# A change to a kernel

A Trainium2 kernel in raw Bass. Each change is traced through the code before it is run; then its result is given, and at the end why.

## The inputs

From the reference program:

~~~python
kernel_name = 'mk_seq_postln_d4_jaxref_r8_19e0b3'
~~~

The reference program's inputs, by name, type and shape:

~~~text
L0_attn_x: float32 [16, 256, 128]
L0_attn_Wq: float32 [6, 128, 128]
L0_attn_bq: float32 [6, 128]
L0_attn_Wk: float32 [6, 128, 128]
L0_attn_bk: float32 [6, 128]
L0_attn_Wv: float32 [6, 128, 128]
L0_attn_bv: float32 [6, 128]
L0_attn_Wo: float32 [6, 128, 128]
L0_attn_bo: float32 [6, 128]
L0_attn_W1: float32 [6, 128, 512]
L0_attn_b1: float32 [6, 512]
L0_attn_W2: float32 [6, 512, 128]
L0_attn_b2: float32 [6, 128]
L0_attn_ln1_g: float32 [6, 128]
L0_attn_ln1_b: float32 [6, 128]
L0_attn_ln2_g: float32 [6, 128]
L0_attn_ln2_b: float32 [6, 128]
L0_attn_lnf_g: float32 [128]
L0_attn_lnf_b: float32 [128]
L0_ffn_shared_w1: float32 [512, 128]
L0_ffn_shared_w2: float32 [128, 512]
L0_ffn_experts_w1: float32 [8, 512, 128]
L0_ffn_experts_w2: float32 [8, 128, 512]
L0_ffn_gate_w: float32 [8, 128]
L1_attn_p20_decay_log: float32 [64]
L1_attn_p20_theta: float32 [64]
L1_attn_ctrl_W: float32 [128, 544]
L1_attn_ctrl_b: float32 [544]
L1_attn_p20c_W: float32 [128, 384]
L1_attn_qconv_w: float32 [128, 4]
L1_attn_kconv_w: float32 [128, 4]
L1_attn_vconv_w: float32 [128, 4]
L1_attn_mnorm_scale: float32 [8]
L1_attn_vnorm_scale: float32 [128]
L1_attn_ramp_logit: float32 [128]
L1_attn_out_W: float32 [256, 128]
L1_attn_out_b: float32 [128]
L1_ffn_w_gate: float32 [352, 128]
L1_ffn_w_up: float32 [352, 128]
L1_ffn_w_down: float32 [128, 352]
L2_attn_Wq: float32 [128, 128]
L2_attn_bq: float32 [128]
L2_attn_Wk: float32 [128, 32]
L2_attn_bk: float32 [32]
L2_attn_Wv: float32 [128, 32]
L2_attn_bv: float32 [32]
L2_attn_Wc: float32 [32, 64]
L2_attn_We: float32 [64, 32]
L2_attn_Wo: float32 [128, 128]
L2_attn_bo: float32 [128]
L2_attn_gamma: float32 [128]
L2_attn_beta: float32 [128]
L2_ffn_w1_w: float32 [512, 128]
L2_ffn_w1_s: float32 [512]
L2_ffn_w2_w: float32 [512, 128]
L2_ffn_w2_s: float32 [512]
L2_ffn_h1_w: float32 [512, 512]
L2_ffn_h1_s: float32 [512]
L2_ffn_h2_w: float32 [512, 512]
L2_ffn_h2_s: float32 [512]
L2_ffn_w3_w: float32 [128, 512]
L2_ffn_w3_s: float32 [128]
L3_attn_Wq: float32 [128, 128]
L3_attn_Wk: float32 [128, 128]
L3_attn_Wv: float32 [128, 128]
L3_attn_Wo: float32 [128, 128]
L3_ffn_w_freq_real: float32 [128, 128]
L3_ffn_w_freq_imag: float32 [128, 128]
L3_ffn_bias: float32 [128]
~~~

## The kernel

This version passes the check below. Parts that the changes do not touch are left out, as marked.

~~~python
import itertools
from contextlib import ExitStack
import numpy as np
import concourse.bass as bass
from concourse import mybir
ALU = mybir.AluOpType
ACT = mybir.ActivationFunctionType
AX_X = mybir.AxisListType.X
F32 = mybir.dt.float32
BF16 = mybir.dt.bfloat16
U32 = mybir.dt.uint32
P = 128
# ... lines 13 to 15 left out
GROUPS = TOKENS // GROUP
TILES = GROUP // P
# ... lines 18 to 81 left out
def _bit_rows():
    bits = ((np.arange(S)[None, :] >> np.arange(BITS)[:, None]) & 1).astype(np.float32)
    q = np.tile(bits * -FAR, (1, HEADS))
    k = np.concatenate([np.tile(bits, (1, HEADS)), -np.ones((3, HEADS * S), np.float32)])
# ... lines 86 to 88 left out
    def __init__(self, c, sb, sem, tag, rows=None, normed=None):
# ... lines 90 to 105 left out
        V = self.c.nc.vector
# ... lines 107 to 111 left out
        V = self.c.nc.vector
# ... lines 113 to 138 left out
    def __init__(self, c, sb, sem, tag, rows=None, normed=None):
# ... lines 140 to 149 left out
        V = self.c.nc.vector
# ... lines 151 to 184 left out
def encoder(c, base):
    nc = c.nc
    with ExitStack() as ctx:
        own = []
        def sem(n):
            own.append(nc.alloc_semaphore(name="enc_" + n))
            return own[-1]
# ... lines 192 to 200 left out
        cut = sb("cut", [P, JT, P], BF16)
# ... lines 202 to 230 left out
        bank = c.bank
# ... lines 232 to 308 left out
        def _(pool):
# ... lines 310 to 384 left out
            def attend(layer, last):
                for u in range(SEQS):
# ... lines 387 to 399 left out
                    elif m:
# ... lines 401 to 429 left out
        def _(pe):
# ... lines 431 to 440 left out
            def fill(layer, nxt, u, f):
# ... lines 442 to 446 left out
                elif f == 0:
# ... lines 448 to 475 left out
            def values(layer, u, T):
# ... lines 477 to 479 left out
                elif T == 2 and layer:
# ... lines 481 to 512 left out
            def up(layer, g, between=lambda f: None):
                pe.wait_ge(N1.s_done, at(layer, GROUPS, g + 1))
                for f in range(4):
                    if g:
                        pe.wait_ge(s_g, at(layer, 4 * GROUPS, 4 * (g - 1) + f + 1))
                    elif f < 3:
# ... lines 519 to 548 left out
            def attend(layer, last_layer):
                for u in range(SEQS):
                    m, odd = u // 2, u % 2
                    for T in range(HT):
# ... lines 553 to 562 left out
                        if T == 0 and not odd and m + 2 < GROUPS:
                            if m >= 2:
                                pe.wait_ge(N1.s_done, at(layer, GROUPS, m - 1))
                            elif m == 0:
# ... lines 567 to 592 left out
                        elif u:
# ... lines 594 to 619 left out
                def turn_rows(g):
                    if g == 1 and not last_layer:
                        pe.wait_ge(N1.s_done, at(layer, GROUPS, GROUPS))
                    elif g == 0:
                        pe.wait_ge(N1.s_done, at(layer, GROUPS, GROUPS - 1))
                    elif g == 6 and not last_layer:
# ... lines 626 to 858 left out
        def _(act):
# ... lines 860 to 891 left out
            def apply2(layer, g, last):
# ... lines 893 to 895 left out
                elif n >= 2:
# ... lines 897 to 977 left out
def rope_attention(c, base):
    nc = c.nc
    with ExitStack() as ctx:
        own = []
        def sem(n):
            own.append(nc.alloc_semaphore(name="rope_" + n))
            return own[-1]
# ... lines 985 to 992 left out
        cut = sb("cut", [P, JT, P], BF16)
# ... lines 994 to 1012 left out
        bank = c.bank
# ... lines 1014 to 1065 left out
        def _(pool):
# ... lines 1067 to 1107 left out
            for u in range(SEQS):
# ... lines 1109 to 1119 left out
                elif m and m + 2 < GROUPS:
# ... lines 1121 to 1123 left out
        def _(pe):
# ... lines 1125 to 1212 left out
            for u in range(SEQS):
                m, odd = u // 2, u % 2
                ahead = odd and m + AHEAD < GROUPS
                for T in range(HT):
# ... lines 1217 to 1226 left out
                    if T == 1 and not odd and m + 1 < GROUPS:
                        if m >= 2:
                            pe.wait_ge(N1.s_done, m - 1)
                        elif m:
# ... lines 1231 to 1234 left out
                    if T == 2 and u + 1 < SEQS:
# ... lines 1236 to 1240 left out
                        elif ahead:
# ... lines 1242 to 1250 left out
                    elif u:
# ... lines 1252 to 1267 left out
                    if T == 3:
                        turn_sums(u, 0)
                        if odd and m:
                            if ahead:
                                pe.wait_ge(s_part, 4 * (m + AHEAD) + 4)
                            elif u + 1 < SEQS:
# ... lines 1274 to 1412 left out
        def sem(n):
            own.append(nc.alloc_semaphore(name="fft_" + n))
            return own[-1]
# ... lines 1416 to 1421 left out
        bank = c.bank
# ... lines 1423 to 1464 left out
                        pe.wait_ge(N[g % 2].s_done, g // 2)
                    N[g % 2].turn(pe, g // 2, bank[4 + g % 2])
        @block.vector
        def _(dve):
            V = nc.vector
            dve.wait_ge(s_a, 1)
            V.tensor_copy(freq_t[:, 0, :], bank[1][:, 0:P])
            V.tensor_copy(freq_t[:, 1, :], bank[2][:, 0:P]).then_inc(s_at, 1)
            dve.wait_ge(s_m, 1)
            V.tensor_tensor(mix[:], bank[3][:, 0:P], c.ident[:], ALU.add).then_inc(s_mix, 1)
            for k in range(GROUPS + 1):
                if k < GROUPS:
                    N[k % 2].statistics(dve, k // 2)
                if k:
                    g = k - 1
                    if g >= 2:
                        dve.wait_ge(N[g % 2].s_turned, g // 2)
                    N[g % 2].apply(dve, g // 2)
        @block.scalar
        def _(act):
            A = nc.scalar
            W.wait(act)
            for k in range(GROUPS + 2):
                if k < GROUPS:
                    act.wait_ge(s_mixed, k + 1)
                    if k >= 2:
                        act.wait_ge(N[k % 2].s_rows, k // 2)
                    A.activation(y[:, k % 2], bank[k % 2], ACT.Identity, bias=W["bias"]).then_inc(s_y, 1)
                if 0 <= k - 1 < GROUPS:
                    g = k - 1
                    if g >= 2:
                        act.wait_ge(N[g % 2].s_normed, g // 2)
                    N[g % 2].move(act, g // 2, bank[2 + g % 2])
                if 0 <= k - 2 < GROUPS:
                    g = k - 2
                    act.wait_ge(N[g % 2].s_turned, g // 2 + 1)
                    A.activation(c.H[:, grp(g)], bank[4 + g % 2], ACT.Copy).then_inc(N[g % 2].s_done, 1)
    return base
EXPERTS = 8
FF = 4 * D
FC = FF // P
SLOT_T = 256
SLOT_TILES = (2 * TOKENS + EXPERTS * (SLOT_T - 1)) // SLOT_T
REGION = TOKENS + SLOT_T
SPARE_TILES = SLOT_TILES - 2 * TOKENS // SLOT_T
SLOT_ROWS = EXPERTS * REGION + SPARE_TILES * SLOT_T
ROW_W = D + 2
WEIGHTS_IN, ROWS_IN, RESULTS_IN = 4, 6, 4
DUMPS = (EXPERTS + SPARE_TILES) * SLOT_T
def experts(c, base):
    nc = c.nc
    with ExitStack() as ctx:
        own = []
        def sem(n):
            own.append(nc.alloc_semaphore(name="moe_" + n))
            return own[-1]
        def sb(n, shape, dt=F32): return ctx.enter_context(nc.sbuf_tensor("moe_" + n, shape, dt))
        W = load_stage(c, ctx, "s2")
        three = [P, TILES, EXPERTS]
        full = [P, TILES, EXPERTS, EXPERTS]
        logits, rank = sb("logits", [P, GROUPS * TILES, EXPERTS]), sb("rank", three)
        above, equal = sb("above", full), sb("equal", full)
        top = sb("top", [P, TILES])
        shifted, weight, first, second = (sb(n, [P, 2, TILES, EXPERTS]) for n in ("shifted", "weight", "first", "second"))
        chosen = sb("chosen", [P, GROUPS * TILES, EXPERTS])
        before = sb("before", [P, GROUPS * TILES + 1, EXPERTS])
        place = sb("place", three)
        mine = sb("mine", [P, 3, TILES, EXPERTS])
        total, share = sb("total", [P, TILES]), sb("share", [P, 3, TILES])
        index = sb("index", [P, GROUPS, 2, TILES], U32)
        xr = sb("xr", [P, 2, GROUPS * TILES, ROW_W])
        acc = sb("acc", [P, GROUPS, TILES, D])
        counts, tiles_of, starts = sb("counts", [P, EXPERTS]), sb("tiles_of", [P, EXPERTS]), sb("starts", [P, EXPERTS + 1])
        over, sums = sb("over", [P, EXPERTS, TOKENS // SLOT_T]), sb("sums", [P, EXPERTS + 1, EXPERTS])
        begun, begin_at = sb("begun", [P, SLOT_TILES, EXPERTS + 1]), sb("begin_at", [P, SLOT_TILES, EXPERTS + 1])
        number, origin = sb("number", [P, SLOT_TILES]), sb("origin", [P, SLOT_TILES])
        ends, expert_of, row_of = sb("ends", [P, EXPERTS], U32), sb("expert_of", [P, SLOT_TILES], U32), sb("row_of", [P, SLOT_TILES], U32)
        act_h = sb("act_h", [P, 2, FC, GROUP])
        wb, xt, xT = sb("wb", [P, WEIGHTS_IN, 2 * FC * P]), sb("xt", [P, ROWS_IN, 2, ROW_W]), sb("xT", [P, 2, SLOT_T])
        y = sb("y", [P, 3, 2, D])
# ... lines 1545 to 1550 stand in the diff
        s_w, s_x = [sem(f"weights_loaded{i}") for i in range(WEIGHTS_IN)], [sem(f"rows_loaded{i}") for i in range(ROWS_IN)]
        s_xTp, s_xT, s_up, s_act, s_y, s_yev = (sem(n) for n in ("tile_turned", "tile_moved", "up_ready", "act_ready", "y_ready", "y_moved"))
        s_ysc = [sem(f"y_scattered{i}") for i in range(3)]
        s_yin, s_both = [sem(f"y_loaded{i}") for i in range(RESULTS_IN)], sem("both_ready")
        bank = c.bank
# ... lines 1556 to 1562 stand in the diff
        y_bank = lambda t: bank[(6, 0)[t % 2]]
        turn_bank = lambda t: bank[(1, 7)[t % 2]]
        half_banks = lambda t, h: bank[2 + 2 * (t % 2) + h]
        tiles = lambda g: slice(g * TILES, (g + 1) * TILES)
        ctx.callback(nc.all_engine_barrier)
        ctx.callback(nc.clear_and_free_semaphores, own)
        block = ctx.enter_context(nc.Block())
        @block.sync
        def _(sp):
            W.start(sp)
            c.ahead["s3"].start(sp)
            spare = EXPERTS * SLOT_T
            sp.dma_start(x_slots[EXPERTS * REGION:].rearrange("(p r) w -> p (r w)", p=P),
                         c.params["moe_fill"][spare:].rearrange("(p r) w -> p (r w)", p=P)).then_inc(s_filled, 16)
            sp.wait_ge(s_table, 1)
            for e in range(EXPERTS):
                at = sp.value_load(ends[0:1, e:e + 1], min_val=0, max_val=SLOT_ROWS - SLOT_T)
                sp.dma_start(x_slots[ds(at, SLOT_T), :].rearrange("(p r) w -> p (r w)", p=P),
                             c.params["moe_fill"][e * SLOT_T:(e + 1) * SLOT_T].rearrange("(p r) w -> p (r w)", p=P)).then_inc(s_filled, 16)
            def weights(t):
                if t >= WEIGHTS_IN:
                    sp.wait_ge(s_y, t - WEIGHTS_IN + 1)
                e = sp.value_load(expert_of[0:1, t:t + 1], min_val=0, max_val=EXPERTS - 1)
                sp.dma_start(wb[:, t % WEIGHTS_IN], c.params["moe_w"][ds(e, 1)].rearrange("a p w -> p (a w)")).then_inc(s_w[t % WEIGHTS_IN], 16)
            def rows(t):
                if t >= ROWS_IN:
                    sp.wait_ge(s_ysc[(t - ROWS_IN) % 3], 32 * ((t - ROWS_IN) // 3 + 1))
                at = sp.value_load(row_of[0:1, t:t + 1], min_val=0, max_val=SLOT_ROWS - SLOT_T)
                sp.dma_start(xt[:, t % ROWS_IN].rearrange("p r w -> p (r w)"),
                             x_slots[ds(at, SLOT_T), :].rearrange("(p r) w -> p (r w)", p=P)).then_inc(s_x[t % ROWS_IN], 16)
            for t in range(WEIGHTS_IN):
                weights(t)
            sp.wait_ge(s_scattered, 16 * 2 * GROUPS * TILES)
            sp.wait_ge(s_filled, 16 * (EXPERTS + 1))
            for t in range(ROWS_IN):
                rows(t)
            for t in range(WEIGHTS_IN, SLOT_TILES):
                weights(t)
                if t + 2 < SLOT_TILES:
                    rows(t + 2)
            for i in range(3):
                sp.wait_ge(s_ysc[i], 32 * len(range(i, SLOT_TILES, 3)))
            for g in range(GROUPS):
                if g >= RESULTS_IN:
                    sp.wait_ge(s_both, g - RESULTS_IN + 1)
                sp.dma_start(yin[:, g % RESULTS_IN].rearrange("p t k d -> p t (k d)"),
                             y_rows[g * 2 * GROUP:(g + 1) * 2 * GROUP].rearrange("(t p k) d -> p t (k d)", t=TILES, k=2)).then_inc(s_yin[g % RESULTS_IN], 16)
        @block.gpsimd
        def _(pool):
            G = nc.gpsimd
            for g in range(GROUPS):
                if g == 0:
                    pool.wait_ge(s_to, 1)
                pool.wait_ge(s_xr, g + 1)
                pool.wait_ge(s_index, g + 1)
                for t in range(TILES):
                    for k in range(2):
                        G.indirect_dma_start(x_slots, bass.IndirectOffsetOnAxis(ap=index[:, g, k, t:t + 1], axis=0),
                                             xr[:, k, g * TILES + t], None).then_inc(s_scattered, 16)
            for t in range(SLOT_TILES):
                pool.wait_ge(s_yev, t + 1)
                for j in range(2):
                    G.indirect_dma_start(y_rows, bass.IndirectOffsetOnAxis(ap=xt[:, t % ROWS_IN, j, D + 1:D + 2].bitcast(U32), axis=0),
                                         y[:, t % 3, j], None).then_inc(s_ysc[t % 3], 16)
            for g in range(GROUPS):
                N.root(pool, g)
                N.centre(pool, g)
        @block.tensor
        def _(pe):
            T_ = nc.tensor
            def choose(g):
                for t in range(TILES):
                    last = T_.matmul(logit_at(g)[:, t * EXPERTS:(t + 1) * EXPERTS], c.H[:, tile_of(g, t)], W["gate"], start=True, stop=True)
                last.then_inc(s_logit, 1)
            def turn_x(g):
                if g >= 2:
                    pe.wait_ge(s_xr, g - 1)
                for t in range(TILES):
                    last = T_.transpose(bank[g % 2][:, t * P:(t + 1) * P], c.H[:, tile_of(g, t)], c.ident)
                last.then_inc(s_turned_x, 1)
            def find_place(g):
                pe.wait_ge(s_chosen, g + 1)
                if g:
                    pe.wait_ge(s_taken, g)
                T_.matmul(place_at(g), W["lower"], chosen[:, tiles(g)].rearrange("p t e -> p (t e)"), start=True, stop=False)
                T_.matmul(place_at(g), c.ones[:], before[:, tiles(g)].rearrange("p t e -> p (t e)"), start=False, stop=True).then_inc(s_place, 1)
            def shared_up(g):
# ... lines 1650 to 1660 stand in the diff
                    for f in range(FC):
                        last = T_.matmul(b[:, sl], act_h[:, g % 2, f, sl], W["w2"][:, f * P:(f + 1) * P], start=(f == 0), stop=(f == FC - 1))
                last.then_inc(s_down, 1)
            def turn_tile(t):
                pe.wait_ge(s_x[t % ROWS_IN], 16 * (t // ROWS_IN + 1))
                if t >= 2:
                    pe.wait_ge(s_xT, t - 1)
                for j in range(2):
                    last = T_.transpose(turn_bank(t)[:, j * P:(j + 1) * P], xt[:, t % ROWS_IN, j, 0:D], c.ident)
                last.then_inc(s_xTp, 1)
            def up(t):
                pe.wait_ge(s_w[t % WEIGHTS_IN], 16 * (t // WEIGHTS_IN + 1))
                pe.wait_ge(s_xT, t + 1)
                if t >= 2:
                    pe.wait_ge(s_act, 2 * t - 2)
                for f in range(FC):
                    last = T_.matmul(half_banks(t, f // 2)[:, (f % 2) * SLOT_T:(f % 2 + 1) * SLOT_T], wb[:, t % WEIGHTS_IN, f * P:(f + 1) * P], xT[:, t % 2],
                                     start=True, stop=True)
                    if f % 2:
                        last.then_inc(s_up, 1)
            def down(t):
                pe.wait_ge(s_act, 2 * t + 2)
                if t >= 2:
                    pe.wait_ge(s_yev, t - 1)
                for j in range(2):
                    for f in range(FC):
                        last = T_.matmul(y_bank(t)[:, j * D:(j + 1) * D], hid(t)[:, f, j * P:(j + 1) * P], wb[:, t % WEIGHTS_IN, (FC + f) * P:(FC + f + 1) * P],
# ... lines 1688 to 1706 stand in the diff
            turn_tile(0)
            turn_tile(1)
            up(0)
            for t in range(SLOT_TILES):
                if t + 1 < SLOT_TILES:
                    up(t + 1)
                if t + 2 < SLOT_TILES:
                    turn_tile(t + 2)
                down(t)
            pe.wait_ge(s_xT, SLOT_TILES)
            for g in range(GROUPS):
                if g >= 2:
                    pe.wait_ge(N.s_done, g - 1)
                N.turn(pe, g, bank[1 + g % 2])
        @block.vector
        def _(dve):
            V = nc.vector
            steps = itertools.count(1)
            def step(ins):
                ins.then_inc(s_step, 1)
                dve.wait_ge(s_step, next(steps))
            tw = xr[:].bitcast(U32)[:, :, :, D + 1]
            W.wait(dve)
# ... lines 1730 to 1737 stand in the diff
                V.tensor_reduce(top[:], logits[:, tiles(g)], AX_X, ALU.max)
                V.tensor_tensor(above[:], other, mine_of, ALU.is_gt)
                step(V.tensor_tensor(equal[:], other, mine_of, ALU.is_equal))
                V.tensor_tensor(shifted[:, g % 2], logits[:, tiles(g)], top[:].unsqueeze(2).broadcast_to(three), ALU.subtract).then_inc(s_shifted, 1)
                step(V.tensor_tensor(equal[:], equal[:], earlier, ALU.mult))
                step(V.tensor_tensor(above[:], above[:], equal[:], ALU.add))
                step(V.tensor_reduce(rank[:], above[:], AX_X, ALU.add))
                V.tensor_scalar(first[:, g % 2], rank[:], 0.5, None, ALU.is_lt)
                step(V.tensor_scalar(chosen[:, tiles(g)], rank[:], 1.5, None, ALU.is_lt))
                V.tensor_tensor(second[:, g % 2], chosen[:, tiles(g)], first[:, g % 2], ALU.subtract)
                for t in range(g * TILES, (g + 1) * TILES - 1):
                    step(V.tensor_tensor(before[:, t + 1], before[:, t], chosen[:, t], ALU.add))
                V.tensor_tensor(before[:, t + 2], before[:, t + 1], chosen[:, t + 1], ALU.add).then_inc(s_chosen, 1)
                dve.wait_ge(s_chosen, g + 1)
            def give_place(g):
                dve.wait_ge(s_place, g + 1)
                V.tensor_tensor(place[:], place_at(g).rearrange("p (t e) -> p t e", t=TILES),
                                W["origins"].unsqueeze(1).broadcast_to(three), ALU.add).then_inc(s_taken, 1)
                dve.wait_ge(s_taken, g + 1)
                V.tensor_tensor(mine[:, 0], place[:], first[:, g % 2], ALU.mult)
                V.tensor_tensor(mine[:, 1], place[:], second[:, g % 2], ALU.mult)
                dve.wait_ge(s_exp, g + 1)
                step(V.tensor_tensor(mine[:, 2], weight[:, g % 2], second[:, g % 2], ALU.mult))
                step(V.tensor_reduce(share[:], mine[:], AX_X, ALU.add))
                V.tensor_copy(index[:, g], share[:, 0:2])
                step(V.tensor_scalar(total[:], share[:, 2], 1.0, None, ALU.add))
                step(V.reciprocal(xr[:, 0, tiles(g), D], total[:]))
                V.tensor_tensor(xr[:, 1, tiles(g), D], xr[:, 0, tiles(g), D], share[:, 2], ALU.mult).then_inc(s_index, 1)
                dve.wait_ge(s_index, g + 1)
# ... lines 1767 to 1781 stand in the diff
            step(V.tensor_reduce(tiles_of[:], over[:], AX_X, ALU.add))
            step(V.tensor_tensor(sums[:], tiles_of[:].unsqueeze(1).broadcast_to([P, EXPERTS + 1, EXPERTS]),
                                 W["below"].rearrange("p (a b) -> p a b", b=EXPERTS), ALU.mult))
            step(V.tensor_reduce(starts[:], sums[:], AX_X, ALU.add))
            table = [P, SLOT_TILES, EXPERTS + 1]
            step(V.tensor_tensor(begun[:], starts[:].unsqueeze(1).broadcast_to(table), W["numbers"].unsqueeze(2).broadcast_to(table), ALU.is_le))
            V.tensor_reduce(number[:], begun[:], AX_X, ALU.add)
            step(V.tensor_tensor(begin_at[:], begun[:], starts[:].unsqueeze(1).broadcast_to(table), ALU.mult))
            step(V.tensor_reduce(origin[:], begin_at[:], AX_X, ALU.max))
            V.tensor_scalar(expert_of[:], number[:], -1.0, EXPERTS - 1.0, ALU.add, ALU.min)
            step(V.scalar_tensor_tensor(out=origin[:], in0=origin[:], scalar=-1.0 * SLOT_T, in1=W["offsets"], op0=ALU.mult, op1=ALU.add))
            V.scalar_tensor_tensor(out=row_of[:], in0=number[:], scalar=1.0 * REGION, in1=origin[:], op0=ALU.mult, op1=ALU.add).then_inc(s_table, 1)
            add_shared(GROUPS - 1)
            for t in range(SLOT_TILES):
                dve.wait_ge(s_xTp, t + 1)
                if t >= 2:
                    dve.wait_ge(s_up, 2 * t - 2)
                V.tensor_copy(xT[:, t % 2], turn_bank(t)[:, 0:SLOT_T]).then_inc(s_xT, 1)
            for g in range(GROUPS):
                dve.wait_ge(s_yin[g % RESULTS_IN], 16 * (g // RESULTS_IN + 1))
                V.tensor_tensor(both[:], yin[:, g % RESULTS_IN, :, 0], yin[:, g % RESULTS_IN, :, 1], ALU.add).then_inc(s_both, 1)
                dve.wait_ge(s_both, g + 1)
                if g >= 2:
                    dve.wait_ge(N.s_normed, g - 1)
                V.tensor_tensor(N.rows[:, g % 2], acc[:, g], both[:], ALU.add).then_inc(N.s_moved, 1)
                N.statistics(dve, g)
        @block.scalar
        def _(act):
            A = nc.scalar
            def move_x(g):
                act.wait_ge(s_turned_x, g + 1)
                b = bank[g % 2].rearrange("p (t d) -> p t d", t=TILES)
                A.activation(xr[:, 0, tiles(g), 0:D], b, ACT.Copy)
                A.activation(xr[:, 1, tiles(g), 0:D], b, ACT.Copy).then_inc(s_xr, 1)
            def gate_exp(g):
                act.wait_ge(s_shifted, g + 1)
                if g >= 2:
                    act.wait_ge(s_index, g - 1)
                A.activation(weight[:, g % 2], shifted[:, g % 2], ACT.Exp).then_inc(s_exp, 1)
            def move_y(t):
                act.wait_ge(s_y, t + 1)
                if t >= 3:
                    act.wait_ge(s_ysc[t % 3], 32 * (t // 3))
                for j in range(2):
                    last = A.activation(y[:, t % 3, j], y_bank(t)[:, j * D:(j + 1) * D], ACT.Copy, scale=xt[:, t % ROWS_IN, j, D:D + 1])
                last.then_inc(s_yev, 1)
            move_x(0)
            for g in range(GROUPS):
                if g + 1 < GROUPS:
                    move_x(g + 1)
                gate_exp(g)
                if g >= 2:
                    act.wait_ge(s_down, g - 1)
                for f in range(FC):
                    act.wait_ge(s_h, g * FC + f + 1)
                    A.activation(act_h[:, g % 2, f], bank[2 + f], ACT.Silu).then_inc(s_silu, 1)
            act.wait_ge(s_down, GROUPS)
            for t in range(SLOT_TILES):
                if t >= 2:
                    act.wait_ge(s_y, t - 1)
                for h in range(2):
                    act.wait_ge(s_up, 2 * t + h + 1)
                    A.activation(hid(t)[:, 2 * h:2 * h + 2].rearrange("p f q -> p (f q)"), half_banks(t, h), ACT.Silu).then_inc(s_act, 1)
                if t:
                    move_y(t - 1)
            move_y(SLOT_TILES - 1)
            def back(g):
                act.wait_ge(N.s_turned, g + 1)
                A.activation(c.H[:, grp(g)], bank[1 + g % 2], ACT.Copy).then_inc(N.s_done, 1)
            for g in range(GROUPS):
                N.apply(act, g)
                if g:
                    back(g - 1)
            back(GROUPS - 1)
    return base
BLK = 16
FF4 = 352
FF4P = 384
XB, HB = D // BLK, FF4P // BLK
class Quantiser:
    LESS = float(np.float32(1.0 - 2.0 ** -24))
    def __init__(self, c, sb, sem, blocks):
        self.nc = c.nc
        self.xn, self.big = sb("q_xn", [P, blocks, BLK]), sb("q_big", [P, blocks, BLK])
        self.scale, self.inv = sb("q_scale", [P, blocks]), sb("q_inv", [P, blocks])
        self.s_step, self.steps = sem("q_step"), 0
    def step(self, dve, ins):
        ins.then_inc(self.s_step, 1)
        self.steps += 1
        dve.wait_ge(self.s_step, self.steps)
    def begin(self, dve, magnitude, x):
        V, B = self.nc.vector, magnitude.shape[1]
        scale, inv = self.scale[:, 0:B], self.inv[:, 0:B]
        self.step(dve, V.tensor_reduce(scale, magnitude, AX_X, ALU.max))
        self.step(dve, V.tensor_scalar(scale, scale, 1.0 / 6.0, 1e-12, ALU.mult, ALU.max))
        self.step(dve, V.reciprocal(inv, scale))
        self.step(dve, V.tensor_scalar(inv, inv, self.LESS, None, ALU.mult))
        self.step(dve, V.tensor_tensor(self.xn[:, 0:B], x, inv.unsqueeze(2).broadcast_to([P, B, BLK]), ALU.mult))
    def powers(self, dve, B):
        V, xn, big = self.nc.vector, self.xn[:, 0:B], self.big[:, 0:B]
        self.step(dve, V.tensor_scalar(big.bitcast(U32), xn.bitcast(U32), 0x7F800000, None, ALU.bitwise_and))
        self.step(dve, V.tensor_scalar(big, big, 1.0, 1.5 * 2.0 ** 22, ALU.max, ALU.mult))
    def cut(self, dve, B):
        V, xn, big = self.nc.vector, self.xn[:, 0:B], self.big[:, 0:B]
        self.step(dve, V.tensor_tensor(xn, xn, big, ALU.add))
        self.step(dve, V.tensor_tensor(xn, xn, big, ALU.subtract))
    def finish(self, dve, B, out, done):
        self.nc.vector.tensor_tensor(out, self.xn[:, 0:B], self.scale[:, 0:B].unsqueeze(2).broadcast_to([P, B, BLK]), ALU.mult).then_inc(done, 1)
def fp4_network(c, base):
    nc = c.nc
    with ExitStack() as ctx:
        own = []
        def sem(n):
            own.append(nc.alloc_semaphore(name="fp4_" + n))
            return own[-1]
        def sb(n, shape, dt=F32): return ctx.enter_context(nc.sbuf_tensor("fp4_" + n, shape, dt))
        W = c.ahead["s4"]
        HBLOCKS, XBLOCKS, WBLOCKS = TILES * FF4 // BLK, GROUP // BLK, 9 * P // BLK
        Q = Quantiser(c, sb, sem, HBLOCKS)
        N = Chain(c, sb, sem, "n_")
        w_abs, wq, wt = sb("w_abs", [P, 9 * P]), sb("wq", [P, 9 * P]), sb("wt", [P, 9 * P])
        x_rows, x_abs, xq_rows, xq = (sb(n, [P, GROUP]) for n in ("x_rows", "x_abs", "xq_rows", "xq"))
        silu = sb("silu", [P, 2, FF4])
        h, h_abs, hq_rows = sb("h", [P, 2, TILES, FF4]), sb("h_abs", [P, TILES, FF4]), sb("hq_rows", [P, TILES, FF4])
        hq = sb("hq", [P, 3, GROUP])
        s_wabs, s_wq, s_wtp, s_wt = sem("weights_abs"), sem("weights_rounded"), sem("weights_turned"), sem("weights_moved")
        s_xr, s_xm, s_xq, s_xt, s_xtm = sem("x_rows_ready"), sem("x_rows_moved"), sem("x_rounded"), sem("x_turned"), sem("x_moved")
        s_gu, s_silu, s_h, s_habs = sem("gate_up_ready"), sem("silu_ready"), sem("h_ready"), sem("h_abs_ready")
        s_hq, s_ht, s_htm = sem("h_rounded"), sem("h_turned"), sem("h_moved")
        bank = c.bank
        grp = lambda g: slice(g * GROUP, (g + 1) * GROUP)
        tile_of = lambda g, t: slice(g * GROUP + t * P, g * GROUP + (t + 1) * P)
        blocks = lambda a: a.rearrange("p (b k) -> p b k", k=BLK)
        rows_of = lambda a: a.rearrange("p t f -> p (t f)")
# ... lines 1916 to 1929 left out
        def _(pe):
# ... lines 1931 to 1947 left out
            for k in SLOTS_K:
# ... lines 1949 to 1958 left out
                if 0 <= k < GROUPS:
                    pe.wait_ge(s_hq, k + 1)
                    for i, (a, w) in enumerate(CHUNKS):
# ... lines 1962 to 1964 left out
                        elif i == 2:
                            pe.wait_ge(s_htm, 3 * k + 1)
                        elif k:
# ... lines 1968 to 1996 left out
        def _(dve):
            V = nc.vector
            def round_x(g):
# ... lines 2000 to 2002 left out
                elif g == 1:
# ... lines 2004 to 2103 left out
def linear_attention(c, base):
    nc = c.nc
    with ExitStack() as ctx:
        own = []
        def sem(n):
            own.append(nc.alloc_semaphore(name="lin_" + n))
            return own[-1]
# ... lines 2111 to 2134 left out
        bank = c.bank
# ... lines 2136 to 2184 left out
        def _(pe):
# ... lines 2186 to 2197 left out
            def sums(g, t):
# ... lines 2199 to 2201 left out
                elif g:
# ... lines 2203 to 2205 left out
                if t % 2:
                    last = T_.matmul(b, c.ones[:], outer[:, g % 2, t - 1], start=False, stop=True)
# ... lines 2208 to 2415 left out
def ternary_network(c, base):
    nc = c.nc
    with ExitStack() as ctx:
        own = []
        def sem(n):
            own.append(nc.alloc_semaphore(name="ter_" + n))
            return own[-1]
# ... lines 2423 to 2430 left out
        bank = c.bank
# ... lines 2432 to 2443 left out
        def _(pe):
# ... lines 2445 to 2451 left out
            def hidden(g, layer, f):
# ... lines 2453 to 2456 left out
                elif f == 0:
# ... lines 2458 to 2579 left out
        def sem(n): return c.sem("del_" + n)
# ... lines 2581 to 2585 left out
        bank = c.bank
# ... lines 2587 to 2591 left out
def delta_inputs(c, base, W, q_all, k_all, ka_all, dec_all, bv_all, pn_all):
    nc = c.nc
    with ExitStack() as ctx:
        own = []
        def sem(n):
            own.append(nc.alloc_semaphore(name="din_" + n))
            return own[-1]
# ... lines 2599 to 2620 left out
        bank = c.bank
# ... lines 2622 to 2650 left out
        def _(pe):
# ... lines 2652 to 2668 left out
            for k in SLOTS_K:
# ... lines 2670 to 2701 left out
                if ahead:
# ... lines 2703 to 2707 left out
                    for t in range(TILES):
                        last = T_.matmul(bank[6][:, t:t + 1], ysq[:, t * P:(t + 1) * P], c.ones[:, 0:1], start=True, stop=True)
# ... lines 2710 to 2713 left out
                if ahead:
# ... lines 2715 to 2718 left out
                    elif now:
# ... lines 2720 to 2900 left out
def delta_scan(c, W, q_all, k_all, ka_all, dec_all, bv_all):
    nc = c.nc
    with ExitStack() as ctx:
        own = []
        def sem(n):
            own.append(nc.alloc_semaphore(name="rule_" + n))
            return own[-1]
# ... lines 2908 to 2924 left out
        bank = c.bank
# ... lines 2926 to 2984 left out
        def _(dve):
# ... lines 2986 to 3007 left out
            def ask(i):
# ... lines 3009 to 3013 left out
                elif i < PAIRS:
# ... lines 3015 to 3068 left out
        def sem(n):
            own.append(nc.alloc_semaphore(name="dout_" + n))
            return own[-1]
# ... lines 3072 to 3081 left out
        bank = c.bank
# ... lines 3083 to 3214 left out
        self.sem = c.sem(f"par_{name}_loaded")
# ... lines 3216 to 3223 left out
def build(nc, x_t, params, layouts, consts_layout, out):
    c = Ctx()
    c.nc, c.params, c.layouts, c.x_t, c.out = nc, params, layouts, x_t, out
    with ExitStack() as ctx:
        def sb(n, shape, dt=F32): return ctx.enter_context(nc.sbuf_tensor(n, shape, dt))
        def sem(n): return ctx.enter_context(nc.semaphore(n))
        c.sem = sem
# ... lines 3231 to 3240 left out
        c.ones = sb("ones", [P, P])
        c.psum = ctx.enter_context(nc.psum_tensor("psum", [P, 8 * 512], F32))
        c.bank = [c.psum[:, b * 512:(b + 1) * 512] for b in range(8)]
# ... lines 3244 to 3251 left out
        with nc.Block() as block:
# ... lines 3253 to 3259 left out
            def _(dve):
# ... lines 3261 to 3264 left out
                nc.vector.memset(c.ones[:], 1.0).then_inc(s_fill, 1)
                dve.wait_ge(s_fill, 1)
        base = 0
        c.ahead, rooms = {}, {}
# ... lines 3269 to 3285 left out
def _host(inp):
# ... lines 3287 to 3337 left out
    e8 = np.arange(EXPERTS)
    lists = lambda w: w.transpose(2, 0, 1).reshape(P, -1)
    seconds = lambda w: w.transpose(2, 0, 1).reshape(FC, P, len(w), D).transpose(1, 2, 0, 3).reshape(P, -1)
    e9, nth = np.arange(EXPERTS + 1), np.arange(SLOT_TILES)
    token2 = 2 * (np.arange(GROUPS * TILES)[None, :] * P + np.arange(P)[:, None])
    row = lambda a: np.broadcast_to(np.asarray(a).reshape(1, -1), (P, np.asarray(a).size))
    out["s2"] = {"w1": lists(m("shared_w1")[None]), "w2": seconds(m("shared_w2")[None]), "gate": m("gate_w").T,
                 "before": row(e8[None, :] < e8[:, None]), "lower": np.arange(P)[:, None] < np.arange(P)[None, :],
# ... lines 3346 to 3383 left out
def kernel(**inputs):
# ... lines 3385 to 3412 left out
    params["moe_w"] = dram("moe_w", np.concatenate([each("w1").transpose(0, 2, 1), each("w2").transpose(0, 2, 1).reshape(EXPERTS, FC, P, D)
                                                    .transpose(0, 2, 1, 3).reshape(EXPERTS, P, FC * D)], 2))
# ... lines 3415 to 3424 left out
~~~

## The check

Each version is built for the chip and then run in the instruction-level simulator with its race detector on. The run must end, and the outputs must be finite and agree with the reference within bounds. A version can fail by a data race, a semaphore race, a deadlock, NaN or inf, wrong values, a read of memory that it has not written, or a refusal by the build. The simulator fills memory that was never written with NaN and refuses most reads of bytes that still belong to an earlier tile.

## Change 1, to the kernel above

~~~diff
--- before.py
+++ after.py
@@ -1545,6 +1545,7 @@
         yin, both = sb("yin", [P, RESULTS_IN, TILES, 2, D]), sb("both", [P, TILES, D])
         N = PairChain(c, sb, sem, "n_")
         s_turned_x, s_xr, s_to, s_logit, s_taken = sem("x_turned"), sem("x_rows_moved"), sem("targets_written"), sem("logits_ready"), sem("place_taken")
+        s_copied = sem("logits_copied")
         s_step, s_shifted, s_exp, s_chosen, s_place, s_index = (sem(n) for n in ("step", "shifted_ready", "exp_ready", "chosen_ready", "place_ready", "index_ready"))
         s_scattered, s_filled, s_counted, s_table = sem("x_scattered"), sem("lists_filled"), sem("counted"), sem("table_ready")
         s_h, s_silu, s_down, s_acc = sem("shared_hidden"), sem("shared_silu"), sem("shared_down"), sem("shared_added")
@@ -1556,7 +1557,9 @@
         grp = lambda g: slice(g * GROUP, (g + 1) * GROUP)
         tile_of = lambda g, t: slice(g * GROUP + t * P, g * GROUP + (t + 1) * P)
         cols = lambda g: slice(g * TILES * EXPERTS, (g + 1) * TILES * EXPERTS)
-        logit_at = lambda g: bank[7][:, cols(g)]
+        BATCHES = ((0, 1, 6), (1, 3, 5), (3, GROUPS, 4))
+        batch_of = lambda g: 0 if g < 1 else 1 if g < 3 else 2
+        logit_at = lambda g: bank[BATCHES[batch_of(g)][2]][:, cols(g)]
         place_at = lambda g: bank[7][:, 0:TILES * EXPERTS]
         x_slots, y_rows = c.params["x_slots"], c.params["y_rows"]
         hid = lambda t: act_h[:, t % 2].rearrange("p f q -> p (f q)")[:, 0:FC * SLOT_T].rearrange("p (f q) -> p f q", f=FC)
@@ -1650,11 +1653,15 @@
                 for f in range(FC):
                     if g:
                         pe.wait_ge(s_silu, (g - 1) * FC + f + 1)
+                    elif f >= 2:
+                        pe.wait_ge(s_copied, (3, 2)[f - 2])
                     T_.matmul(bank[2 + f], W["w1"][:, f * P:(f + 1) * P], c.H[:, grp(g)], start=True, stop=True).then_inc(s_h, 1)
             def shared_down(g):
                 pe.wait_ge(s_silu, (g + 1) * FC)
                 if g:
                     pe.wait_ge(s_acc, g)
+                else:
+                    pe.wait_ge(s_copied, 1)
                 b = bank[6]
                 for t in range(TILES):
                     sl = slice(t * P, (t + 1) * P)
@@ -1688,19 +1695,23 @@
                                          start=(f == 0), stop=(f == FC - 1))
                 last.then_inc(s_y, 1)
             W.wait(pe)
-            for g in range(GROUPS):
-                choose(g)
+            choose(0)
             turn_x(0)
             turn_x(1)
+            choose(1)
+            choose(2)
             for g in range(GROUPS):
                 find_place(g)
+                if g == 0:
+                    for ahead in range(3, GROUPS):
+                        choose(ahead)
                 if g + 2 < GROUPS:
                     turn_x(g + 2)
                 shared_up(g)
                 if g:
                     shared_down(g - 1)
             pe.wait_ge(s_taken, GROUPS)
-            T_.matmul(logit_at(0)[:, 0:EXPERTS], c.ones[:], before[:, GROUPS * TILES], start=True, stop=True).then_inc(s_counted, 1)
+            T_.matmul(place_at(0)[:, 0:EXPERTS], c.ones[:], before[:, GROUPS * TILES], start=True, stop=True).then_inc(s_counted, 1)
             shared_down(GROUPS - 1)
             pe.wait_ge(s_xr, GROUPS)
             pe.wait_ge(s_acc, GROUPS)
@@ -1730,8 +1741,12 @@
             V.tensor_copy(tw, W["targets"].rearrange("p (k t) -> p k t", k=2)).then_inc(s_to, 1)
             V.memset(before[:, 0], 0.0)
             earlier = W["before"].rearrange("p (a b) -> p a b", a=EXPERTS).unsqueeze(1).broadcast_to(full)
-            dve.wait_ge(s_logit, GROUPS)
-            step(V.tensor_copy(logits[:], bank[7][:, 0:GROUPS * TILES * EXPERTS].rearrange("p (t e) -> p t e", e=EXPERTS)))
+            def take_logits(i):
+                lo, hi, b = BATCHES[i]
+                dve.wait_ge(s_logit, hi)
+                V.tensor_copy(logits[:, lo * TILES:hi * TILES],
+                              bank[b][:, lo * TILES * EXPERTS:hi * TILES * EXPERTS].rearrange("p (t e) -> p t e", e=EXPERTS)).then_inc(s_copied, 1)
+                dve.wait_ge(s_copied, i + 1)
             def choose(g):
                 mine_of = logits[:, tiles(g)].unsqueeze(3).broadcast_to(full)
                 other = logits[:, tiles(g)].unsqueeze(2).broadcast_to(full)
@@ -1767,15 +1782,21 @@
             def add_shared(g):
                 dve.wait_ge(s_down, g + 1)
                 V.tensor_tensor(acc[:, g], bank[6].rearrange("p (t d) -> p t d", t=TILES), xr[:, 0, tiles(g), 0:D], ALU.add).then_inc(s_acc, 1)
+            take_logits(0)
             choose(0)
             for g in range(GROUPS):
-                if g + 1 < GROUPS:
+                if g == 1:
+                    take_logits(1)
+                    choose(1)
+                elif g == 2:
+                    take_logits(2)
+                if 1 <= g < GROUPS - 1:
                     choose(g + 1)
                 give_place(g)
                 if g:
                     add_shared(g - 1)
             dve.wait_ge(s_counted, 1)
-            step(V.tensor_copy(counts[:], logit_at(0)[:, 0:EXPERTS]))
+            step(V.tensor_copy(counts[:], place_at(0)[:, 0:EXPERTS]))
             V.tensor_tensor(ends[:], counts[:], W["origins"], ALU.add)
             step(V.tensor_tensor(over[:], counts[:].unsqueeze(2).broadcast_to([P, EXPERTS, TOKENS // SLOT_T]),
                                  W["steps"].unsqueeze(1).broadcast_to([P, EXPERTS, TOKENS // SLOT_T]), ALU.is_gt))
~~~

### Trace

1. The hunks, in order.
 - Hunk 1 adds semaphore `s_copied`, made by `sem`, so it is appended to `own` and cleared with the rest.
 - Hunk 2 moves the logits from bank 7 to bank 6 (g=0), bank 5 (g=1,2) and bank 4 (g=3 up). `place_at` stays in bank 7, columns 0 to `TILES * EXPERTS`.
 - Hunk 3 adds waits on `s_copied` in `shared_up` (only g=0, f>=2) and in `shared_down(0)`.
 - Hunk 4 splits the `choose` calls on PE around the turns and `find_place(0)`, and renames the count matmul's output to `place_at(0)`.
 - Hunk 5 replaces the single logit copy by `take_logits(i)`, which increments `s_copied`.
 - Hunk 6 reorders the DVE loop: batch 0 first, batch 1 at g=1, batch 2 at g=2. It also renames the counts read.

2. Sizes. `FC = FF // P` with `FF = 4 * D`. `c.H` tiles are P by P and turned into D columns, and `hid(t)[:, 2 * h:2 * h + 2]` for h in 0,1 covers four chunks, so FC is 4. Then `(3, 2)[f - 2]` is defined for f=2 and f=3. GROUPS is computed on a line left out. `BATCHES` needs more than 3 groups, and the encoder's `elif g == 6` on group numbers supports at least 7. The argument below needs only g=0, 1 and 2.

3. PE, first trips.
 - `choose(0)` writes bank 6, and its last matmul takes `s_logit` to 1.
 - `turn_x(0)` and `turn_x(1)` write banks 0 and 1 and have no wait for g<2.
 - `choose(1)` and `choose(2)` write disjoint columns of bank 5, taking `s_logit` to 3.
 - `find_place(0)` waits `s_chosen` >= 1.

 Is bank 6 being read by DVE while PE writes it? DVE's read waits `s_logit` >= 1. PE's next write of bank 6 is `shared_down(0)`, guarded by `pe.wait_ge(s_copied, 1)`. The two are ordered both ways.

4. DVE, start. `take_logits(0)` has lo=0, hi=1, b=6. It waits `s_logit` >= 1, copies bank 6 into `logits[:, 0:TILES]`, increments `s_copied` to 1 and waits for it. Source and destination are both three-dimensional after the rearrange, with `TILES` by `EXPERTS` elements, and a VectorE PSUM read into SBUF is legal. `choose(0)` then reads only tiles(0), written under that name, and takes `s_chosen` to 1.

5. Can `find_place(0)` proceed? It needs `s_chosen` >= 1, which step 4 gives without any help from PE beyond `choose(0)`. Its two matmuls write bank 7 and take `s_place` to 1. Bank 7 no longer holds logits, so nothing there is overwritten.

6. DVE at g=0. The `if g == 1` and `elif g == 2` arms are skipped, and `1 <= g` is false, so `give_place(0)` follows. It waits `s_place` >= 1 (step 5) and `s_exp` >= 1. ACT runs `move_x(0)`, then `move_x(1)` (needs `s_turned_x` >= 2, given in step 3), then `gate_exp(0)` (needs `s_shifted` >= 1, given by `choose(0)`). So `give_place(0)` completes with `s_taken` = 1 and `s_index` = 1.

7. PE goes on at g=0. `choose(3)` up to the last group write bank 4, with no wait, taking `s_logit` to GROUPS. DVE at this time reads banks 6, 7 or 5, never 4, because `take_logits(2)` waits `s_logit` >= GROUPS. That rules out a bank conflict on bank 4 here. `turn_x(2)` waits `s_xr` >= 1, met by `move_x(0)`.

8. `shared_up(0)` on PE. f=0 and f=1 write banks 2 and 3 freely. At f=2 the new branch is taken: `elif f >= 2: pe.wait_ge(s_copied, (3, 2)[f - 2])`, which is a wait for `s_copied` >= 3. Three increments exist in total, one per `take_logits`. So PE stands here until `take_logits(2)` has run. When does DVE reach it?

9. DVE at g=1. `take_logits(1)` waits `s_logit` >= 3, copies bank 5 and takes `s_copied` to 2. `choose(1)` takes `s_chosen` to 2. Since `1 <= 1 < GROUPS - 1`, `choose(2)` follows and takes `s_chosen` to 3. Its logits, tiles(2), are in batch 1, so they are present. Next is `give_place(1)`, whose first line is `dve.wait_ge(s_place, g + 1)`, that is `s_place` >= 2.

10. Who brings `s_place` to 2? Only the last matmul of `find_place`, once per group. `find_place(0)` gave 1. `find_place(1)` is the first call of PE's g=1 trip, and that trip begins only after `shared_up(0)` in the g=0 trip. PE stands inside `shared_up(0)` at f=2 on `s_copied` >= 3.

11. Could `s_copied` reach 3 from elsewhere? Its only increment is in `take_logits`. The third call is in `elif g == 2`, after `give_place(1)` and `add_shared(0)` in DVE's order. DVE stands in `give_place(1)`. So PE waits for DVE's `take_logits(2)`, and DVE waits for PE's `find_place(1)`. The waits are blocking ones on two in-order instruction streams. PE's reorder window pulls only LDWEIGHTS ahead, not a later matmul past a wait, so no schedule breaks the cycle.

12. Does the f=3 wait or `shared_down(0)` matter? The f=3 wait asks for 2, which DVE reaches on its own at g=1, so it would pass. `shared_down(0)` has a second question: `add_shared(0)` follows `give_place(1)` on DVE and needs `s_down` >= 1, from PE's g=1 trip. With `s_copied` at 3 earlier, that would work as before. Only the bank 4 wait closes a cycle.

13. The other engines. ACT takes `s_h` 1 and 2 for group 0, then waits `s_h` >= 3, which f=2 never issues. GpSimd scatters group 0, then waits `s_index` >= 2. SP waits `s_table`. None can release PE or DVE.

14. The remaining places. The count matmul into `place_at(0)[:, 0:EXPERTS]` follows `pe.wait_ge(s_taken, GROUPS)`, and its reader waits `s_counted`. It names the same bank 7 columns as before. `s_logit` and `s_copied` each have one incrementing engine, so no wait can be met by a foreign increment. Every new operand is legal for its engine.

15. Weighing. Up to the stop, the bank 4, 5, 6 and 7 accesses are ordered, and no unwritten bytes are read. The stop itself is certain on every schedule: PE at `shared_up(0)`, f=2, with `s_copied` at 2 of 3, and DVE at `give_place(1)`, with `s_place` at 1 of 2. The forecast is a deadlock in the experts stage, before any other fault could appear.

Verdict before the run: it deadlocks (chance of passing: 2 in 100).

### Result

The version deadlocked.

~~~text
DeadlockException: Deadlock detected!
simulate(): machine quiescent with 34 timeline(s) still parked — deadlock:
  core 0 I-31566: parked on SemWait { wait: SyncWait { sync_type: semaphore, id: 141, ant_name: Some("moe_table_ready"), wait_mode: sem_ge_imm, wait_value: Some(1), wait_reg: None }, receive_overhead_ns: 0 }
  core 0 I-32886: parked on SemWait { wait: SyncWait { sync_type: semaphore, id: 137, ant_name: Some("moe_index_ready"), wait_mode: sem_ge_imm, wait_value: Some(2), wait_reg: None }, receive_overhead_ns: 8 }
  core 0 I-33424: parked on SemWait { wait: SyncWait { sync_type: semaphore, id: 131, ant_name: Some("moe_logits_copied"), wait_mode: sem_ge_imm, wait_value: Some(3), wait_reg: None }, receive_overhead_ns: 29 }
  core 0 I-34642: parked on SemWait { wait: SyncWait { sync_type: semaphore, id: 136, ant_name: Some("moe_place_ready"), wait_mode: sem_ge_imm, wait_value: Some(2), wait_reg: None }, receive_overhead_ns: 7 }
[cut]
~~~

## Trying a fix

Steps 8 to 11 found it: the PE wait for `moe_logits_copied` >= 3 and the DVE wait for `moe_place_ready` >= 2 close the cycle. The third copy must precede `give_place(1)`; moving it there keeps bank 4's guard, which `shared_up(0)` needs before overwriting the logits.

~~~diff
--- before.py
+++ after.py
@@ -1789,5 +1789,4 @@
                     take_logits(1)
                     choose(1)
-                elif g == 2:
                     take_logits(2)
                 if 1 <= g < GROUPS - 1:
~~~

`take_logits(2)` now needs only `s_logit` >= GROUPS, which PE supplies before `shared_up(0)`. It raises `s_copied` to 3, PE passes f=2 and f=3, and `find_place(1)` then serves `give_place(1)`. Batch 2 is still copied before `choose(3)`, and the increments keep their order. The remaining risk is a fault that the stop hid, in the reuse of `shifted` or banks 4 to 6; the printed waits cover each of these. Chance of passing: 93 in 100.

The patched version passed the check.

The run confirms that the experts stage ends and that its waits raise no race or wrong values; the patched version was not run on a chip. The patch cures the fault. It gives up the late copy of batch 2: `give_place(1)` now stands behind the logits of all groups. "The third copy must precede `give_place(1)`" holds only while PE and ACT keep their order; moving `find_place(1)`, `gate_exp(1)` and the copy together could also serve.

## Why change 1 failed

The deciding rule comes from the code: an in-order queue must not block on an increment that lies behind its own later work. Before the change, the logits lay in bank 7 and one copy took them all before any `give_place`. `shared_up(0)` wrote banks that held no logits and needed no wait on a copy. A chip would hang too, since these are ordinary semaphore waits that nothing else increments.

The trace in hindsight. The forecast was right: steps 8 to 11 hold and decide the case. Step 13 gives the waits of GpSimd and SP that follow from the stop. ACT's wait on `s_h` is not among the printed entries, yet it closes a second path: `give_place(1)` also needs `s_exp` >= 2, and `gate_exp(1)` stands behind the Silu work of f=2 and f=3. A repair that moved `find_place(1)` alone would have stopped there. The same holds for `add_shared(0)`, whose `s_down` comes after `shared_up(0)`. The patched version puts the copy ahead of all three waits. One statement of step 2 is false: GROUPS is not computed on a line left out, since `GROUPS = TOKENS // GROUP` is printed. What is left out are the values of `TOKENS`, `GROUP` and `D`, so FC and the lower limit of GROUPS are inferred; the cycle needs only the first groups and f=2.

To carry over. When one bulk copy is split into batches and a bank is reused behind a count of those copies, check on the copying engine that every wait placed before the copy that completes the awaited count can be met without anything that the waiting engine issues after its own wait, and follow such waits through third engines too.
